# A change to a kernel

A Trainium2 kernel in Tile. Each change is traced through the code before it is run; then its result is given, and at the end why.

## The kernel

This version passes the check below.

~~~python
from contextlib import ExitStack
import concourse.bass as bass
import concourse.tile as tile
from concourse import mybir
from concourse.masks import make_block_diagonal
from concourse._compat import with_exitstack
F32 = mybir.dt.float32
AF = mybir.ActivationFunctionType
ALU = mybir.AluOpType
AX = mybir.AxisListType
PSUM = bass.MemoryType.PSUM
DRAM = bass.MemoryType.DRAM
P = 128
H = W = 28
HW = H * W
NPAD = (H + 2) * W
K = 16
NCH = 2
NRT = 128
NT = NRT // 4
NQ = NT // 4
PART = 384
NLT = NQ * 9 // 4
ROWS = 9 * NCH
GN_EPS = 1e-5
BN_EPS = 1e-5
S_MIN, S_MAX = 1e-26, 1e32
ONE = ROWS
SUM = 9
PXT = ((0, 384), (384, 400))
MAXED = (0,)
LEAN = 0.2
REACH = 5.0
SHIFT = 25.0
def chan(rt, j):
    return rt + NRT * j
def prow(j, s):
    return 9 * j + 3 * (s % 3) + s // 3
def ctile(i, t):
    return (i + t) % 4
def places():
    first = [chan(rt, j) for m in MAXED for rt in range(16 * m, 16 * m + 16) for j in range(NCH)]
    return first + [c for c in range(NCH * NRT) if c not in first]
@with_exitstack
def kernel_body(
    ctx: ExitStack,
    tc: tile.TileContext,
    x: bass.AP,
    wd1: bass.AP,
    cw1: bass.AP,
    ws1: bass.AP,
    cent2: bass.AP,
    cw2: bass.AP,
    wsub2: bass.AP,
    sorting: bass.AP,
    where: bass.AP,
    nhalf: bass.AP,
    consts: bass.AP,
    vec: bass.AP,
    se_w1: bass.AP,
    se_b1: bass.AP,
    se_w2: bass.AP,
    out: bass.AP,
):
    nc = tc.nc
    B, C, _ = x.shape
    NB = C // P
    RED = se_w1.shape[1]
    const = ctx.enter_context(tc.tile_pool(name="const", bufs=1))
    dram = ctx.enter_context(tc.tile_pool(name="dram", bufs=1, space=DRAM))
    small = ctx.enter_context(tc.tile_pool(name="small", bufs=3))
    p_acc = ctx.enter_context(tc.tile_pool(name="p_acc", bufs=1, space=PSUM))
    p_ring = ctx.enter_context(tc.tile_pool(name="p_ring", bufs=1, space=PSUM))
    gmat = const.tile([P, P], F32, name="gmat")
    make_block_diagonal(nc, gmat, 8)
    ctx.enter_context(tc.manual_schedule())
    ring = [p_ring.tile([P, 2, 512], F32, name=f"pair{i}") for i in range(3)]
    turn = [0]
    def pair():
        turn[0] += 1
        return ring[turn[0] % 3]
    def bank():
        return pair()[:, 0]
    def free_bank(o):
        return p_acc.tile([P, 512], F32, tag=f"acc{o}", name=f"acc{o}")
    def spare():
        return ring[(turn[0] + 1) % 3][:, 1]
    def view(t, off, dims):
        return bass.AP(t.tensor, t.offset + off, [list(d) for d in dims])
    d_pat = [dram.tile([NRT * ROWS, HW], F32, name=f"pat{i}") for i in range(4)]
    nc.scalar.preload_act_table_set("natural_log_exp_and_others")
    xpool = ctx.enter_context(tc.tile_pool(name="xpool", bufs=2))
    xs = {}
    def load_x(b, xb, eng=nc.gpsimd):
        t = xpool.tile([P, NB, HW], F32, tag="xt", name="xt")
        eng.dma_start(t, xb.rearrange("(b p) n -> p b n", p=P))
        xs[b] = t
    load_x(0, x[0], nc.sync)
    def load(ap, name):
        t = const.tile(list(ap.shape), F32, name=name)
        nc.sync.dma_start(t, ap)
        return t
    vecs = load(vec, "vecs")
    c2_sb = const.tile([P, NB, K * 9], F32, name="c2_sb")
    nc.sync.dma_start(c2_sb, cent2.rearrange("(b p) m -> p b m", p=P))
    hpool = ctx.enter_context(tc.tile_pool(name="hpool", bufs=1))
    sort_sb = hpool.tile([P, NB * HW], F32, tag="y", name="sort_sb")
    n_in = sorting.shape[1]
    nc.sync.dma_start(sort_sb[:, :n_in], sorting)
    ident, ranks = sort_sb[:, :P], sort_sb[:, P + 2 * C : P + 3 * C]
    number = sort_sb[:, n_in - NB : n_in]
    earlier = sort_sb[:, P : P + 2 * C].rearrange("p (b c) -> p b c", b=NB)
    perm = sort_sb[:, n_in : n_in + NB * C].rearrange("p (b c) -> p b c", b=NB)
    nhalf_sb = load(nhalf, "nhalf_sb")
    wd = [load(wd1, "wd0"), const.tile([P, NT, 32], F32, name="wd1")]
    pts = [const.tile([P, 4, 400], F32, name=f"pt{i}") for i in range(6)]
    def ones_row(t):
        nc.sync.dma_start(t[ONE::32], view(consts, 0, [[0, 4], [0, 4], [1, 400]]))
    for t in pts[:3]:
        ones_row(t)
    raw = [t.rearrange("p a n -> p (a n)")[:, :1536].rearrange("p (i b m) -> p i b m", i=2, b=NB) for t in pts[3:]]
    for i in range(NLT * P // PART):
        nc.sync.dma_start(raw[i // 2][:, i % 2], ws1[:, i * PART : (i + 1) * PART].rearrange("(b p) m -> p b m", p=P))
    cw = [const.tile([P, NT, 32], F32, name=f"cw{l}") for l in range(2)]
    def load_codes(l):
        nc.sync.dma_start(cw[l], (cw1, cw2)[l])
    ws = [const.tile([P, NLT, C], F32, name=f"ws{l}") for l in range(2)]
    nc.gpsimd.memset(wd[1], 0.0)
    w1_sb = const.tile([P, NB, RED], F32, name="w1_sb")
    nc.sync.dma_start(w1_sb, se_w1.rearrange("(b p) r -> p b r", p=P))
    w2_sb = load(se_w2, "w2_sb")
    b1_sb = const.tile([RED, 1], F32, name="b1_sb")
    nc.sync.dma_start(b1_sb, se_b1.rearrange("(p o) -> p o", o=1))
    ims = [const.tile([P, NB, NPAD], F32, name=f"im{l}") for l in range(2)]
    sides = {dx: const.tile([P, NB, NPAD], F32, name=f"side{dx}") for dx in (0, 2)}
    def rows(t):
        return t.rearrange("p b (r w) -> p b r w", w=W)
    for t in ims + list(sides.values()):
        nc.vector.memset(rows(t)[:, :, 0 :: H + 1], 0.0)
    for dx, col in ((0, 0), (2, W - 1)):
        nc.vector.memset(rows(sides[dx])[:, :, 1 : H + 1, col : col + 1], 0.0)
    nc.vector.tensor_scalar_mul(gmat, gmat, 1.0 / 8.0)
    mhalf = const.tile([P, NB], F32, name="mhalf")
    nc.vector.memset(mhalf, -0.5)
    ones_sq = const.tile([P, P], F32, name="ones_sq")
    nc.vector.memset(ones_sq, 1.0)
    for t in ring:
        nc.vector.memset(t[:, :, 400:416], 1.0)
    totals = [const.tile([P, 13 * 8], F32, name=f"total{i}") for i in range(2)]
    for t in totals:
        nc.gpsimd.memset(t, 0.0)
    nb2_sb = const.tile([P, NB], F32, name="nb2_sb")
    nc.vector.tensor_scalar_mul(nb2_sb, vecs[:, :, 8], -1.0)
    def rsqrt(dst, src, eps, n):
        t = small.tile([P, n], F32, name="rs_t")
        nc.gpsimd.tensor_scalar(t, src, eps, None, op0=ALU.add)
        nc.gpsimd.tensor_tensor(dst, t, mhalf[:, :n], ALU.pow)
    bn = []
    def bn_setup():
        for l in range(2):
            ga, be, mu, va = (vecs[:, :, 4 * l + i] for i in range(4))
            sc = const.tile([P, NB], F32, name=f"bnsc{l}")
            sh = const.tile([P, NB], F32, name=f"bnsh{l}")
            rsqrt(sc, va, BN_EPS, NB)
            nc.vector.tensor_mul(sc, sc, ga)
            nc.vector.tensor_mul(sh, mu, sc)
            nc.vector.tensor_sub(sh, be, sh)
            bn.append((sc, sh))
    def scratch(n):
        return kpool.tile([P, 13, 64], F32, tag="k", name="scratch").rearrange("p i m -> p (i m)")[:, :n]
    bar = const.tile([P, NB, 9], F32, name="bar")
    c2_less = const.tile([P, NB, 10 * K], F32, name="c2_less")
    def lessen_codes():
        less = c2_less.rearrange("p b (s k) -> p b s k", k=K)
        for b in range(NB):
            nc.vector.tensor_sub(
                less[:, b, :9], c2_sb[:, b].rearrange("p (k s) -> p s k", s=9), bar[:, b].unsqueeze(2).to_broadcast([P, 9, K])
            )
        sq = scratch(NB * K * 9)
        nc.vector.tensor_mul(sq, c2_sb.rearrange("p b m -> p (b m)"), c2_sb.rearrange("p b m -> p (b m)"))
        nc.vector.tensor_reduce(less[:, :, 9], sq.rearrange("p (b k s) -> p b k s", b=NB, s=9), axis=AX.X, op=ALU.add)
        nc.vector.tensor_scalar(less[:, :, 9], less[:, :, 9], -0.5, -SHIFT / 2, op0=ALU.mult, op1=ALU.add)
    def sort_keys():
        sc, sh = bn[0]
        key = small.tile([P, NB], F32, name="key")
        by_tap = c2_sb.rearrange("p b (k s) -> p b s k", s=9)
        mean, way = (small.tile([P, NB, 9], F32, name=f"c2_{v}") for v in ("mean", "way"))
        nc.vector.tensor_reduce(mean, by_tap, axis=AX.X, op=ALU.add)
        nc.vector.tensor_reduce(way, by_tap, axis=AX.X, op=ALU.max)
        nc.vector.tensor_scalar_mul(mean, mean, 1.0 / K)
        nc.vector.tensor_sub(way, way, mean)
        nc.vector.tensor_reduce(key, way, axis=AX.X, op=ALU.add)
        nc.vector.scalar_tensor_tensor(bar, way, LEAN, mean, op0=ALU.mult, op1=ALU.add)
        t = small.tile([P, NB], F32, name="key_t")
        nc.vector.tensor_scalar_mul(t, sc, -1.0)
        nc.vector.tensor_max(t, t, sc)
        nc.vector.scalar_tensor_tensor(t, t, REACH, sh, op0=ALU.mult, op1=ALU.add)
        nc.vector.tensor_mul(key, key, t)
        ps = bank()
        for b in range(NB):
            dg = scratch(P)
            nc.vector.tensor_scalar_mul(dg, ident, key[:, b : b + 1])
            nc.tensor.matmul(ps[:, b * P : (b + 1) * P], lhsT=ones_sq, rhs=dg, start=True, stop=True)
        row = epool.tile([P, 2, 416], F32, tag="e", name="row")[:, 0, :C]
        nc.vector.tensor_copy(row, ps[:, :C])
        return row
    def sort_ranks(row):
        own = small.tile([P, NB], F32, name="key_own")
        rank = small.tile([P, NB], F32, name="rank")
        for b in range(NB):
            dg = scratch(P)
            nc.vector.tensor_mul(dg, row[:, b * P : (b + 1) * P], ident)
            nc.vector.tensor_reduce(own[:, b : b + 1], dg, axis=AX.X, op=ALU.add)
            gt = scratch(C)
            eq = scratch(C)
            nc.vector.scalar_tensor_tensor(eq, row, own[:, b : b + 1], earlier[:, b], op0=ALU.is_equal, op1=ALU.mult)
            nc.vector.scalar_tensor_tensor(gt, row, own[:, b : b + 1], eq, op0=ALU.is_gt, op1=ALU.add)
            nc.vector.tensor_reduce(rank[:, b : b + 1], gt, axis=AX.X, op=ALU.add)
            nc.vector.tensor_scalar(perm[:, b], ranks, rank[:, b : b + 1], None, op0=ALU.is_equal)
    order = const.tile([P, NB], F32, name="order")
    def sort_bn():
        both = small.tile([P, NB, 3], F32, name="bn_both")
        for i, v in enumerate((*bn[0], number)):
            nc.vector.tensor_copy(both[:, :, i], v)
        ps = bank()
        for v in range(NB):
            for b in range(NB):
                nc.tensor.matmul(
                    ps[:, 3 * v : 3 * v + 3], lhsT=perm[:, b, v * P : (v + 1) * P], rhs=both[:, b],
                    start=(b == 0), stop=(b == NB - 1),
                )
        for i, v in enumerate((*bn[0], order)):
            nc.vector.tensor_copy(v, ps[:, i : 3 * NB : 3])
    def sort_ws1(i):
        t = raw[i // 2][:, i % 2]
        for j in range(PART // P):
            ps = free_bank((i + j) % 2)
            for b in range(NB):
                nc.tensor.matmul(
                    ps[:, :C], lhsT=t[:, b, j * P : (j + 1) * P], rhs=perm[:, b], start=(b == 0), stop=(b == NB - 1)
                )
            w = ws[0][:, i * PART // P + j]
            if j == 1:
                nc.vector.tensor_copy(w, ps[:, :C])
            else:
                nc.scalar.copy(w, ps[:, :C])
    d_c2 = [dram.tile([C, m], F32, name=f"dc2{i}") for i, m in enumerate((9 * K, 10 * K))]
    def sort_c2(i):
        rhs, d = (c2_sb, c2_less)[i], d_c2[i]
        m = rhs.shape[2]
        t = scratch(NB * m).rearrange("p (b m) -> p b m", b=NB)
        for v in range(NB):
            ps = free_bank(v)
            for b in range(NB):
                nc.tensor.matmul(
                    ps[:, :m], lhsT=perm[:, b, v * P : (v + 1) * P], rhs=rhs[:, b], start=(b == 0), stop=(b == NB - 1)
                )
            nc.scalar.copy(t[:, v], ps[:, :m])
        nc.gpsimd.dma_start(view(d, 0, [[m, P], [P * m, NB], [1, m]]), t)
    def place_wd2(j, s):
        m = 10 * K
        nc.sync.dma_start(
            wd[1][prow(j, s) if s < 9 else ONE :: 32, :, K * j : K * j + K],
            view(d_c2[1], NRT * j * m + s * K, [[m, 4], [4 * m, NT], [1, K]]),
        )
    def place_cw2(c, t, j):
        i, m = (c - t) % 4, K * 9
        p = 32 * c + K * j
        nc.sync.dma_start(
            cw[1][p : p + K, t::4, K * j : K * j + 9],
            view(d_c2[0], (NRT * j + 4 * t + i) * m, [[9, K], [16 * m, NQ], [1, 9]]),
        )
    src = const.tile([P, NLT], mybir.dt.uint32, name="src")
    wh = []
    def load_where():
        t = tpool.tile([P, 832], F32, tag="z", name="where")[:, : where.shape[1]]
        nc.sync.dma_start(t, where)
        wh.append(t)
    def scale_rows():
        t = wh[0]
        by = small.tile([P, NB, NLT], F32, name="row_by", bufs=1)
        for b in range(NB):
            nc.vector.tensor_scalar_mul(by[:, b], t[:, 4 * P : 4 * P + NLT], order[:, b : b + 1])
        wh.append(by)
    def find_rows():
        by, t = wh.pop(), wh.pop()
        ps = bank()[:, :NLT]
        for c0, c1, part in ((0, 2 * NQ, 0), (2 * NQ, NLT, 1)):
            for b in range(NB):
                nc.tensor.matmul(
                    ps[:, c0:c1], lhsT=t[:, (2 * part + b) * P : (2 * part + b + 1) * P], rhs=by[:, b, c0:c1],
                    start=(b == 0), stop=(b == NB - 1),
                )
        nc.vector.tensor_scalar(
            src[:, : 2 * NQ], ps[:, : 2 * NQ], 9.0, t[:, 4 * P + NLT : 4 * P + NLT + 1], op0=ALU.mult, op1=ALU.add
        )
        nc.vector.tensor_scalar(src[:, 2 * NQ :], ps[:, 2 * NQ :], 9.0, 8.0, op0=ALU.mult, op1=ALU.add)
    def fetch_ws2(g):
        nc.gpsimd.indirect_dma_start(
            out=ws[1][:, g], out_offset=None, in_=wsub2.rearrange("c (s o) -> (c s) o", s=9),
            in_offset=bass.IndirectOffsetOnAxis(ap=src[:, g : g + 1], axis=0),
        )
    squares = []
    def square_codes():
        wf = wd[0].rearrange("p t m -> p (t m)")
        for c0 in range(0, NT * 32, 384):
            n = min(384, NT * 32 - c0)
            sq = tpool.tile([P, 832], F32, tag="z", name="sq")[:, :n]
            nc.gpsimd.tensor_tensor(sq, wf[:, c0 : c0 + n], wf[:, c0 : c0 + n], ALU.mult)
            squares.append((c0, n, sq))
    def setup_codes():
        wf = wd[0].rearrange("p t m -> p (t m)")
        for c0, n, sq in squares:
            ps = bank()
            nc.tensor.matmul(ps[:, :n], lhsT=nhalf_sb, rhs=sq, start=True, stop=True)
            nc.vector.tensor_add(wf[:, c0 : c0 + n], wf[:, c0 : c0 + n], ps[:, :n])
    tpool = ctx.enter_context(tc.tile_pool(name="tpool", bufs=3))
    epool = ctx.enter_context(tc.tile_pool(name="epool", bufs=4))
    npool = ctx.enter_context(tc.tile_pool(name="npool", bufs=2))
    kpool = ctx.enter_context(tc.tile_pool(name="kpool", bufs=3))
    qpool = ctx.enter_context(tc.tile_pool(name="qpool", bufs=3))
    spool = ctx.enter_context(tc.tile_pool(name="spool", bufs=2))
    gst = {}
    nrm = {}
    def gn_stats(b, k, i):
        if (k, i) == (0, 0):
            gst[b] = small.tile([P, NB, 2], F32, name="gn_mv"), small.tile([P, NB, 2, 6], F32, name="gn_st")
        mv, st = gst[b]
        nc.vector.bn_stats(st[:, k, i, :], xs[b][:, k, i * (HW // 2) : (i + 1) * (HW // 2)])
        if i == 1:
            nc.vector.bn_aggr(mv[:, k, :], st[:, k])
    def gn_mean(b):
        mv, _ = gst[b]
        ps = spare()[:, : 2 * NB]
        nc.tensor.matmul(ps, lhsT=gmat, rhs=mv.rearrange("p b t -> p (b t)"), start=True, stop=True)
        gm = small.tile([P, NB, 2], F32, name="gn_gm", bufs=6)
        nc.scalar.copy(gm.rearrange("p b t -> p (b t)"), ps)
        dv = small.tile([P, NB], F32, name="gn_dv")
        nc.gpsimd.tensor_sub(dv, mv[:, :, 0], gm[:, :, 0])
        nc.gpsimd.tensor_mul(dv, dv, dv)
        gst[b] = gm, dv
    def gn_var(b):
        gm, dv = gst.pop(b)
        ps = spare()[:, :NB]
        nc.tensor.matmul(ps, lhsT=gmat, rhs=dv, start=True, stop=True)
        var = small.tile([P, NB], F32, name="gn_var")
        nc.scalar.copy(var, ps)
        nc.gpsimd.tensor_add(var, var, gm[:, :, 1])
        rstd = small.tile([P, NB], F32, name="gn_rstd", bufs=6)
        rsqrt(rstd, var, GN_EPS, NB)
        nb = small.tile([P, NB], F32, name="gn_nb", bufs=6)
        nc.gpsimd.tensor_mul(nb, gm[:, :, 0], rstd)
        nc.gpsimd.tensor_scalar(nb, nb, -1.0, None, op0=ALU.mult)
        nrm[b] = rstd, nb
    def gn_apply(b, k):
        rstd, nb = nrm[b]
        nc.scalar.activation(
            ims[0][:, k, W : W + HW], xs[b][:, k], AF.Identity, bias=nb[:, k : k + 1], scale=rstd[:, k : k + 1]
        )
        if k == NB - 1:
            xs.pop(b)
    def shift(l, dx, k):
        img, to = rows(ims[l])[:, k, 1 : H + 1], rows(sides[dx])[:, k, 1 : H + 1]
        if dx == 0:
            nc.scalar.copy(to[:, :, 1:W], img[:, :, 0 : W - 1])
        else:
            nc.scalar.copy(to[:, :, 0 : W - 1], img[:, :, 1:W])
    STEPS = [(dx, k, h) for h in range(2) for dx in (1, 0, 2) for k in range(NB)]
    def to_pat(l, i, pat, px=0, n=HW, eng=nc.gpsimd):
        dx, k, h = STEPS[i]
        p0, m = P // 2 * h, P // 2
        v = (ims[l] if dx == 1 else sides[dx])[p0 : p0 + m, k, px:]
        eng.dma_start(
            view(pat, (ROWS * p0 + 9 * k + 3 * dx) * HW + px, [[ROWS * HW, m], [HW, 3], [1, n]]),
            bass.AP(v.tensor, v.offset, [list(v.ap[0]), [W, 3], [1, n]]),
        )
    ys = {}
    se = {}
    def se_hidden(b):
        _, ysum = ys[b]
        ps = spare()[:, :1]
        n = 0
        for k in range(NB):
            for i in range(2):
                nc.tensor.matmul(
                    ps[0:RED], lhsT=w1_sb[:, k, :], rhs=ysum[:, k, i : i + 1],
                    start=(n == 0), stop=(n == 2 * NB - 1),
                )
                n += 1
        hid = small.tile([RED, 1], F32, name="se_hid")
        nc.scalar.activation(hid, ps[0:RED], AF.Relu, bias=b1_sb, scale=1.0 / HW)
        se[b] = hid
    def se_gate(b):
        hid = se.pop(b)
        ps = spare()[:, :NB]
        for k in range(NB):
            nc.tensor.matmul(
                ps[:, k : k + 1], lhsT=w2_sb[:, k * P : (k + 1) * P], rhs=hid, start=True, stop=True
            )
        gt = small.tile([P, NB], F32, name="se_gt")
        for k in range(NB):
            nc.scalar.activation(
                gt[:, k : k + 1], ps[:, k : k + 1], AF.Exp, bias=nb2_sb[:, k : k + 1], scale=-1.0
            )
        se[b] = gt
    def se_scale(b):
        gt = se[b]
        nc.vector.tensor_scalar_add(gt, gt, 1.0)
        nc.vector.reciprocal(gt, gt)
        se[b] = gt
    def half(k, i):
        return slice(None), k, slice(i * (HW // 2), (i + 1) * (HW // 2))
    def gate(b, k, i):
        gt, nb = se[b], nrm[b][1]
        y = ys[b][0][half(k, i)]
        nc.scalar.activation(y, y, AF.Identity, bias=nb[:, k : k + 1], scale=gt[:, k : k + 1])
    def finish(b, k, i):
        y, xt = ys[b][0][half(k, i)], xs[b][half(k, i)]
        rstd, _ = nrm[b]
        nc.vector.scalar_tensor_tensor(y, xt, rstd[:, k : k + 1], y, op0=ALU.mult, op1=ALU.add)
    def relu(b, k, i):
        y = ys[b][0][half(k, i)]
        nc.scalar.activation(y, y, AF.Relu)
    def residual(b, k, i):
        y = ys[b][0][half(k, i)]
        nc.gpsimd.tensor_add(y, y, xs[b][half(k, i)])
    def relu_residual(b, k, i):
        y = ys[b][0][half(k, i)]
        nc.vector.scalar_tensor_tensor(y, y, 0.0, xs[b][half(k, i)], op0=ALU.max, op1=ALU.add)
    def store(b, ob, eng=nc.gpsimd):
        eng.dma_start(ob.rearrange("(b p) n -> p b n", p=P), ys.pop(b)[0])
        for d in (se, nrm, xs):
            d.pop(b)
    def normed(k, i):
        return ims[0][:, k, W + i * (HW // 2) : W + (i + 1) * (HW // 2)]
    def gate_norm(b, k, i):
        y, gt = ys[b][0][half(k, i)], se[b]
        nc.vector.scalar_tensor_tensor(y, y, gt[:, k : k + 1], normed(k, i), op0=ALU.mult, op1=ALU.add)
    def gate_only(b, k, i):
        y, gt = ys[b][0][half(k, i)], se[b]
        nc.scalar.activation(y, y, AF.Identity, scale=gt[:, k : k + 1])
    def add_norm(b, k, i):
        y = ys[b][0][half(k, i)]
        nc.gpsimd.tensor_add(y, y, normed(k, i))
    def store_part(b, ob, k, i):
        v = slice(i * (HW // 2), (i + 1) * (HW // 2))
        nc.sync.dma_start(ob[k * P : (k + 1) * P, v], ys[b][0][:, k, v])
    def patches(u, tile):
        px, n = u["px"]
        pt = pts[tile]
        for i in range(4):
            nc.sync.dma_start(
                pt[32 * i : 32 * i + ROWS, :, :n],
                view(u["pat"], (16 * u["m"] + i) * ROWS * HW + px, [[HW, ROWS], [4 * ROWS * HW, 4], [1, n]]),
            )
        u["pt"] = pt
    def logits(u):
        rows = ONE + 1
        l, n = u["l"], u["px"][1]
        ps = [pair(), pair()]
        for t in range(4):
            for i in range(4):
                c = 32 * ctile(i, t)
                nc.tensor.matmul(
                    ps[t // 2][c : c + 32, t % 2, :n],
                    lhsT=wd[l][32 * i : 32 * i + rows, 4 * u["m"] + t, :],
                    rhs=u["pt"][32 * i : 32 * i + rows, t, :n],
                    start=True, stop=True,
                )
        u["lg"] = ps
    def blocks(u):
        return (u["px"][1] + 31) // 32
    def a_turn(u):
        nb = blocks(u)
        u["z"] = []
        for ps in u.pop("lg"):
            z = tpool.tile([P, 832], F32, tag="z", name="z")
            nc.vector.transpose(z[:, : 64 * nb].rearrange("p (t m) -> p t m", t=2), ps[:, :, : 32 * nb])
            u["z"].append(z[:, : 64 * nb])
    def by_code(z):
        return z.rearrange("p (g k) -> p g k", k=K)
    def a_max(u, v):
        mx = small.tile([P, 52], F32, name="mx")[:, : 4 * blocks(u)]
        nc.vector.tensor_reduce(mx, by_code(u["z"][v]), axis=AX.X, op=ALU.max)
        u["mx", v] = mx
    def a_less(u, v):
        z, mx = by_code(u["z"][v]), u.pop(("mx", v))
        nc.gpsimd.tensor_tensor(z, z, mx.unsqueeze(2).to_broadcast(list(z.shape)), ALU.subtract)
    def e_tile():
        return epool.tile([P, 2, 416], F32, tag="e", name="e")
    def a_back(u, v):
        e = e_tile()
        z = u["z"][v]
        nc.vector.transpose(e[:, :, : 32 * blocks(u)], z.rearrange("p (t m) -> p t m", t=2))
        u.setdefault("e", []).append(e)
    def a_exp(u):
        n = u["px"][1]
        u.pop("z")
        for e in u["e"]:
            nc.scalar.activation(e[:, :, :n], e[:, :, :n], AF.Exp, scale=2.0)
    def b_exp(u):
        n = u["px"][1]
        u["e"] = []
        for ps in u.pop("lg"):
            e = e_tile()
            nc.scalar.activation(e[:, :, :n], ps[:, :, :n], AF.Exp, scale=2.0)
            u["e"].append(e)
    def b_num(u):
        l, n = u["l"], u["px"][1]
        es = u.pop("e")
        u["nm"] = [pair(), pair()]
        for t in range(4):
            for i in range(4):
                c = 32 * ctile(i, t)
                nc.tensor.matmul(
                    u["nm"][t // 2][32 * i : 32 * i + 32, t % 2, :n],
                    lhsT=cw[l][c : c + 32, 4 * u["m"] + t, :],
                    rhs=es[t // 2][c : c + 32, t % 2, :n],
                    start=True, stop=True,
                )
    def b_turn(u):
        nb = blocks(u)
        nt = npool.tile([P, 13, 4, 32], F32, tag="nt", name="nt")
        for v, ps in enumerate(u.pop("nm")):
            nc.vector.transpose(
                nt[:, :nb, 2 * v : 2 * v + 2].rearrange("p b t r -> p t b r"),
                ps[:, :, : 32 * nb].rearrange("p t (b r) -> p t b r", r=32),
            )
        rc = small.tile([P, 104], F32, name="rc")
        u["nt"] = nt[:, :nb].rearrange("p b t (j r) -> p (b t j) r", j=2)
        nc.vector.reciprocal(rc[:, : 8 * nb], u["nt"][:, :, SUM])
        u["rc"] = rc[:, : 8 * nb]
    tails = {}
    def c_scale(u):
        nb, m = blocks(u), u["m"]
        key = u["key"], m // 4
        nt, rc = u.pop("nt"), u.pop("rc")
        q = kpool.tile([P, 13, 64], F32, tag="k", name="k")
        nc.gpsimd.tensor_tensor(
            q[:, :nb].rearrange("p b (a s) -> p (b a) s", s=8), nt[:, :, :8],
            rc.unsqueeze(2).to_broadcast([P, 8 * nb, 8]), ALU.mult,
        )
        if m % 4 == 0:
            tails[key] = spool.tile([P, 13, 32], F32, tag="tail", name="tail")
        nc.gpsimd.tensor_tensor(
            tails[key][:, :nb, 8 * (m % 4) : 8 * (m % 4) + 8],
            nt[:, :, 8].rearrange("p (b a) -> p b a", a=8), rc.rearrange("p (b a) -> p b a", a=8), ALU.mult,
        )
        if not u["maxed"]:
            for t, v in zip(totals, (nt[:, :, SUM], rc)):
                nc.gpsimd.tensor_add(t[:, : 8 * nb], t[:, : 8 * nb], v)
        u["k"] = q
    def c_turn(u):
        nb, m = blocks(u), u["m"]
        q = qpool.tile([P, 2, 416], F32, tag="q", name="q")
        nc.vector.transpose(
            q[:, :, : 32 * nb].rearrange("p h (b r) -> p h b r", r=32),
            u.pop("k")[:, :nb].rearrange("p b (h r) -> p h b r", h=2),
        )
        u["q"] = [q[:, 0], q[:, 1]]
        if m % 4 == 3:
            q = spool.tile([P, 416], F32, tag="qt", name="qt")
            nc.vector.transpose(q[:, : 32 * nb], tails.pop((u["key"], m // 4))[:, :nb].rearrange("p b r -> p (b r)"))
            u["q"].append(q)
    accs = {}
    def c_look(u, o, h):
        l, m, n = u["l"], u["m"], u["px"][1]
        key = u["key"], o
        first, last = (m, h) == (0, 0), (m, h) == (NQ - 1, 2)
        if first:
            accs[key] = p_acc.tile([P, 512], F32, tag=f"acc{o}", name=f"acc{o}")
        nc.tensor.matmul(
            accs[key][:, :n], lhsT=ws[l][:, 2 * m + h if h < 2 else 2 * NQ + m // 4, o * P : (o + 1) * P],
            rhs=u["q"][h][:, :n], start=first, stop=last,
        )
        if last:
            evacuate(u, o, accs.pop(key))
    def evacuate(u, o, acc):
        l, b, pi = u["l"], u["b"], u["pi"]
        px, n = u["px"]
        sc, sh = bn[l]
        if l == 0:
            nc.scalar.activation(
                ims[1][:, o, W + px : W + px + n], acc[:, :n], AF.Relu,
                bias=sh[:, o : o + 1], scale=sc[:, o : o + 1],
            )
        else:
            if b not in ys:
                y = hpool.tile([P, NB, HW], F32, tag="y", name="y")
                ysum = small.tile([P, NB, 2], F32, name="ysum")
                ys[b] = y, ysum
            y, ysum = ys[b]
            nc.scalar.activation(
                y[:, o, px : px + n], acc[:, :n], AF.Identity,
                bias=sh[:, o : o + 1], scale=sc[:, o : o + 1], accum_out=ysum[:, o, pi : pi + 1],
            )
    LC = 4
    LOOKS = [(m, o, h) for m in range(NQ) for o in range(2) for h in range(3 if m % 4 == 3 else 2)]
    LOGITS, LOAD, MOVE, EXP, LOOK_A, NUM, TURN, SMALL, LOOK_B, MAX, LOOK_C, TURN_BACK, REST = range(13)
    class Plan:
        def __init__(self, step, lead, lb, eng=nc.gpsimd):
            self.eng = eng
            self.step = step
            self.lead = lead
            self.lb = lb
            self.ns = len(PXT) * NQ * step
            self.lc = LC if step == 1 else 3
            self.end = self.ns + self.lc * step
            self.jobs = {}
            self.tiles = []
            self.loads = []
            self.bare = set()
        def at(self, slot, pos, f, *a):
            self.jobs.setdefault((slot, pos), []).append((f, a))
        def emit(self):
            free = [-99] * len(pts)
            for slot, last, u in sorted(self.loads, key=lambda v: v[:2]):
                tile = free.index(min(free))
                assert free[tile] <= slot
                free[tile] = last
                self.at(slot, LOAD, patches, u, tile)
            for n0, of in self.tiles:
                slots = [n0 + (self.lc + q) * self.step for q in range(NQ)]
                more = [2 if s in self.bare else 1 if (s, MAX) in self.jobs else 0 for s in slots]
                k, room = 0, len(LOOKS) - sum(more)
                for q, s in enumerate(slots):
                    n = (q + 1) * room // NQ - q * room // NQ + more[q]
                    a, b = (n - 4, n - 2) if (s, MAX) in self.jobs else (n - n // 2, n)
                    for i, (m, o, h) in enumerate(LOOKS[k : k + n]):
                        self.at(s, LOOK_A if i < a else LOOK_B if i < b else LOOK_C, c_look, of[m], o, h)
                    k += n
            for key in sorted(self.jobs):
                for f, a in self.jobs[key]:
                    f(*a)
        def stage(self, l, b, pat, s0, maxed):
            at = self.at
            for pi, px in enumerate(PXT):
                n0 = s0 + pi * NQ * self.step
                of = []
                for m in range(NQ):
                    s = n0 + m * self.step
                    u = {"l": l, "b": b, "pi": pi, "px": px, "pat": pat, "key": (l, b, pi), "m": m, "maxed": m in maxed}
                    of.append(u)
                    if m in maxed:
                        a = s - self.lb
                        self.loads.append((a - self.lead, a, u))
                        at(a, MAX, logits, u)
                        at(a, MAX, a_turn, u)
                        for v in range(2):
                            at(a + 1 + v, TURN_BACK, a_max, u, v)
                            at(a + 2 + v, REST, a_less, u, v)
                        at(s - 1, TURN_BACK, a_back, u, 0)
                        at(s, EXP, a_back, u, 1)
                        at(s, EXP, a_exp, u)
                        self.bare.add(s)
                    else:
                        self.loads.append((s - self.lead, s, u))
                        at(s, LOGITS, logits, u)
                        at(s, EXP, b_exp, u)
                    at(s + 1, NUM, b_num, u)
                    at(s + 1, TURN, b_turn, u)
                    at(s + 1, TURN, c_scale, u)
                    at(s + 2, TURN_BACK, c_turn, u)
                self.tiles.append((n0, of))
        def prep(self, l, pat, t):
            for i, dx in enumerate((0, 2)):
                for k in range(NB):
                    self.at(t + 2 * i + k, REST, shift, l, dx, k)
            for i in range(len(STEPS)):
                self.at(t + i, REST, to_pat, l, i, pat, 0, HW, self.eng)
        def prep_near(self, l, pat, t):
            for i, dx in enumerate((0, 2)):
                for k in range(NB):
                    self.at(t + i, REST, shift, l, dx, k)
            step = {v: i for i, v in enumerate(STEPS)}
            put = lambda s, dx, k, h, px: self.at(s, REST, to_pat, l, step[dx, k, h], pat, *PXT[px])
            if l == 0:
                for i in range(len(STEPS)):
                    put(t + i // 3 if i < 6 else t - 1 + i // 2, *STEPS[i], 0)
                late = [(dx, k, h, 1) for h in range(2) for dx in ((1, 0, 2), (0, 2, 1))[h] for k in range(NB)]
                for i, v in enumerate(late):
                    put(t + 5 + i // 2, *v)
                return
            first = [(dx, k, 0, 0) for dx in (1, 0, 2) for k in range(NB)]
            image = [(1, k, h, px) for h, px in ((0, 1), (1, 0), (1, 1)) for k in range(NB)]
            sides = [(dx, k, 0, 1) for dx in (0, 2) for k in range(NB)]
            sides += [(dx, k, 1, px) for dx in (0, 2) for px in range(2) for k in range(NB)]
            for i, v in enumerate(first):
                put(t + i // 3, *v)
            for i, v in enumerate(image):
                put(t + 2 + i // 2, *v)
            for i, v in enumerate(sides):
                put(t + 5 + i // 2, *v)
        def norm(self, b, t, first=None):
            for n, (k, i) in enumerate((k, i) for k in range(NB) for i in range(2)):
                self.at(t - 8 + n if first is None else first + n // 2, REST, gn_stats, b, k, i)
            self.at(t - 3, SMALL, gn_mean, b)
            self.at(t - 1, SMALL, gn_var, b)
            for k in range(NB):
                self.at(t + k, REST, gn_apply, b, k)
        def close_last(self, b, ob, te):
            self.at(te, SMALL, se_hidden, b)
            self.at(te + 1, SMALL, se_gate, b)
            at = lambda *a: self.at(te + 1, REST, *a)
            at(se_scale, b)
            at(gate_only, b, 0, 0)
            at(add_norm, b, 0, 0)
            at(relu, b, 0, 0)
            at(residual, b, 0, 0)
            for k, i in ((0, 1), (1, 0), (1, 1)):
                at(gate_norm, b, k, i)
                at(relu_residual, b, k, i)
            for k, i in ((0, 1), (1, 0), (0, 0), (1, 1)):
                at(store_part, b, ob, k, i)
        def close(self, b, ob, te, pace):
            self.at(te, SMALL, se_hidden, b)
            self.at(te + 1, SMALL, se_gate, b)
            self.at(te + 1, REST, se_scale, b)
            for n, (k, i) in enumerate((k, i) for k in range(NB) for i in range(2)):
                self.at(te + 2 + n // max(pace, 2), REST, gate, b, k, i)
                self.at(te + 3 + n // pace, REST, finish, b, k, i)
                if pace == 4 and n % 2:
                    self.at(te + 4, REST, relu_residual, b, k, i)
                else:
                    self.at(te + 4 + n // pace, REST, relu, b, k, i)
                    self.at(te + (4 if pace == 4 else 5 + n // pace), REST, residual, b, k, i)
            self.at(te + 5 + 3 // pace, REST, store, b, ob, self.eng)
    good = small.tile([P, 2], F32, name="good")
    def watch():
        for i, lim in enumerate((S_MAX, 1.0 / S_MIN)):
            t = small.tile([P, 1], F32, name="ext")
            nc.vector.tensor_reduce(t, totals[i], axis=AX.X, op=ALU.max)
            nc.vector.tensor_scalar(good[:, i : i + 1], t, lim, None, op0=ALU.is_le)
    NS = len(PXT) * NQ
    stages = [(0, 0)]
    for b in range(B):
        if b + 1 < B:
            stages.append((0, b + 1))
        stages.append((1, b))
    def pat_of(l, b):
        return d_pat[2 * l + b % 2]
    for k in range(NB):
        for i in range(2):
            gn_stats(0, k, i)
    bn_setup()
    gn_mean(0)
    gn_var(0)
    row = sort_keys()
    square_codes()
    sort_ranks(row)
    setup_codes()
    for k in range(NB):
        gn_apply(0, k)
    for i, (dx, k, h) in enumerate(STEPS[: len(STEPS) // 2]):
        if dx != 1:
            shift(0, dx, k)
        to_pat(0, i, d_pat[0], *PXT[0], eng=nc.gpsimd if dx == 0 else nc.sync)
    sort_ws1(0)
    sort_bn()
    lessen_codes()
    plan = Plan(1, 3, 5)
    for si, (l, b) in enumerate(stages):
        t = si * NS
        plan.stage(l, b, pat_of(l, b), t, () if l == 0 else MAXED)
        if l == 0 and b >= 1:
            n0 = {1: 9, 2: 24}.get(b, t - 2 * NS + 1)
            if b == 1:
                plan.at(0, REST, load_x, b, x[b], nc.sync)
            else:
                plan.at(n0 - 11, REST, load_x, b, x[b])
            plan.norm(b, n0, 3 if b == 1 else None)
            if b == 1:
                plan.prep_near(0, pat_of(0, b), 10)
            else:
                plan.prep(0, pat_of(0, b), {2: 33, 3: 57}.get(b, t - 2 * NS + 3))
        if l == 1:
            if b in (0, B - 1):
                plan.prep_near(1, pat_of(1, b), t - NS + LC + (1 if b == 0 else 0))
            else:
                plan.prep(1, pat_of(1, b), 45 if b == 1 else t - 2 * NS + LC + 1)
            plan.at(t + NS, REST, load_x, b, x[b])
            if b < B - 1:
                plan.close(b, out[b], t + NS + LC, 1 if b < B - 2 else 4)
            else:
                plan.at(t + NS + LC - 1, REST, watch)
                plan.at(t + NS + LC - 1, REST, nc.gpsimd.drain)
                plan.close_last(b, out[b], t + NS + LC)
    plan.at(-1, REST, load_codes, 0)
    for i in range(len(STEPS) // 2, len(STEPS)):
        plan.at(-1, REST, to_pat, 0, i, d_pat[0], *PXT[0], nc.sync)
    for i in range(len(STEPS)):
        plan.at(1 + i // 3 if i < 6 else i // 2, REST, to_pat, 0, i, d_pat[0], *PXT[1])
    for i, (slot, pos) in enumerate(((-1, REST), (-1, REST), (0, LOOK_A), (0, LOOK_B), (1, LOOK_B))):
        plan.at(slot, pos, sort_ws1, i + 1)
    for i in range(3):
        plan.at(i - 1, REST, ones_row, pts[3 + i])
    plan.at(3, REST, load_codes, 1)
    for i in range(2):
        plan.at(2 + i, LOOK_B, sort_c2, i)
    plan.at(2, REST, load_where)
    plan.at(4, REST, scale_rows)
    plan.at(6, SMALL, find_rows)
    for g in range(NLT):
        plan.at(8 + g * 4 // 3, REST, fetch_ws2, g)
    for i, (j, s) in enumerate((j, s) for j in range(NCH) for s in range(10)):
        plan.at(6 + i // 3, REST, place_wd2, j, s)
    for i, (j, c, t) in enumerate((j, c, t) for j in range(NCH) for c in range(4) for t in range(4)):
        plan.at(12 + i // 2, REST, place_cw2, c, t, j)
    plan.emit()
    ps = bank()
    nc.tensor.matmul(ps[0:1, 0:2], lhsT=ones_sq[:, 0:1], rhs=good, start=True, stop=True)
    count = small.tile([1, 1], F32, name="count")
    nc.vector.tensor_reduce(count, ps[0:1, 0:2], axis=AX.X, op=ALU.add)
    bad = small.tile([1, 1], mybir.dt.int32, name="bad")
    nc.vector.tensor_scalar(bad, count, -1.0, 2.0 * P, op0=ALU.mult, op1=ALU.add)
    flag = nc.values_load(bad[0:1, 0:1])
    with tc.If(flag > 0):
        with tc.For_i(0, B) as bi:
            load_x("g", x[bass.ds(bi, 1)].rearrange("o c n -> (o c) n"), nc.sync)
            plan = Plan(8, 3, 5, nc.sync)
            plan.norm("g", 4)
            plan.prep(0, d_pat[0], 8)
            s0 = 32
            plan.stage(0, "g", d_pat[0], s0, range(NQ))
            plan.prep(1, d_pat[2], s0 + plan.end)
            s1 = s0 + plan.end + 24
            plan.stage(1, "g", d_pat[2], s1, range(NQ))
            plan.at(s1 + plan.end - 4, REST, load_x, "g", x[bass.ds(bi, 1)].rearrange("o c n -> (o c) n"), nc.sync)
            plan.close("g", out[bass.ds(bi, 1)].rearrange("o c n -> (o c) n"), s1 + plan.end, 1)
            plan.emit()
_NAMES = ("L0_conv_centroids1", "L0_conv_centroids2"), ("L0_conv_wsub1", "L0_conv_wsub2")
def _lay_out(inputs):
    import numpy as np
    f = lambda n: np.asarray(inputs[n], dtype=np.float32)
    x = f("x")
    bsz, ch = x.shape[:2]
    arrays = {"in_x": x.reshape(bsz, ch, -1)}
    for l in range(2):
        cent, wsub = f(_NAMES[0][l]), f(_NAMES[1][l])
        wd = np.zeros((P, NT, 32), np.float32)
        cw = np.zeros((P, NT, 32), np.float32)
        ws = np.zeros((P, NLT, ch), np.float32)
        for rt in range(NRT):
            t, i = divmod(rt, 4)
            m, t4 = divmod(t, 4)
            for j in range(NCH):
                c, p = chan(rt, j), 32 * ctile(i, t) + K * j
                cw[p : p + K, t, K * j + SUM] = 1.0
                if l == 1:
                    continue
                for s in range(9):
                    wd[32 * i + prow(j, s), t, K * j : K * j + K] = cent[c, :, s]
                    cw[p : p + K, t, K * j + s] = cent[c, :, s]
                    if s < 8:
                        ws[32 * i + 16 * (t4 % 2) + 8 * j + s, 2 * m + t4 // 2] = wsub[c, s]
                    else:
                        ws[32 * i + 8 * (m % 4) + 2 * t4 + j, 2 * NQ + m // 4] = wsub[c, s]
        if l == 1:
            arrays["in_cent2"], arrays["in_cw2"], arrays["in_wsub2"] = cent.reshape(ch, -1), cw, wsub.reshape(ch, -1)
            continue
        arrays["in_wd1"], arrays["in_cw1"], arrays["in_ws1"] = wd, cw, ws.transpose(2, 1, 0).reshape(ch, -1)
    c = np.arange(ch)
    ranks = np.zeros(ch, np.float32)
    ranks[places()] = c
    earlier = (c[None, :] < c[:, None]).astype(np.float32)
    number = np.arange(P, dtype=np.float32)[:, None]
    arrays["in_sorting"] = np.concatenate(
        [np.eye(P, dtype=np.float32), earlier[:P], earlier[P:], np.tile(ranks, (P, 1)), number, number + P], 1
    )
    where = np.zeros((P, 4 * P + NLT + 1), np.float32)
    for rt in range(NRT):
        t, i = divmod(rt, 4)
        m, t4 = divmod(t, 4)
        for j in range(NCH):
            r = 32 * i + 16 * (t4 % 2) + 8 * j
            where[rt, j * P + r : j * P + r + 8] = 1.0
            where[rt, (2 + j) * P + 32 * i + 8 * (m % 4) + 2 * t4 + j] = 1.0
        where[rt, 4 * P + 2 * m + t4 // 2] = where[rt, 4 * P + 2 * NQ + m // 4] = 1.0
    where[:, 4 * P + NLT] = np.arange(P) % 8
    arrays["in_where"] = where
    nhalf = np.zeros((P, P), np.float32)
    for i in range(4):
        nhalf[32 * i : 32 * i + 32, 32 * i + ONE] = -0.5
    arrays["in_nhalf"] = nhalf
    arrays["in_consts"] = np.ones((1, HW), np.float32)
    names = [f"L0_conv_bn{l}_{v}" for l in "12" for v in ("gamma", "beta", "mean", "var")] + ["L0_conv_se_b2"]
    arrays["in_vec"] = np.stack([f(n).reshape(-1, P).T for n in names], axis=2)
    for n in ("se_w1", "se_b1", "se_w2"):
        arrays["in_" + n] = f("L0_conv_" + n)
    return {n: np.ascontiguousarray(a) for n, a in arrays.items()}, x.shape
def kernel(**inputs):
    import concourse.bacc as _bacc
    import concourse.tile as _tile
    from concourse import mybir as _mybir
    from concourse.bass_utils import run_bass_kernel_spmd as _run
    nc = _bacc.Bacc("TRN2", target_bir_lowering=False, num_devices=1)
    arrays, shape = _lay_out(inputs)
    args = [nc.dram_tensor(n, a.shape, _mybir.dt.from_np(a.dtype), kind="ExternalInput").ap() for n, a in arrays.items()]
    flat = arrays["in_x"].shape
    args.append(nc.dram_tensor("out_0_dram", flat, _mybir.dt.float32, kind="ExternalOutput").ap())
    with _tile.TileContext(nc) as tc:
        kernel_body(tc, *args)
    r = _run(nc, [arrays], core_ids=[0])
    return r.results[0]["out_0_dram"].reshape(shape)
~~~

## The check

Each version is built for the chip and then run in the instruction-level simulator with its race detector on. The run must end, and the outputs must be finite and agree with the reference within bounds. A version can fail by a data race, a semaphore race, a deadlock, NaN or inf, wrong values, a read of memory that it has not written, or a refusal by the build. The simulator fills memory that was never written with NaN and refuses most reads of bytes that still belong to an earlier tile. Tile gives a tile its slot at its first write; tiles of one tag take their slots in the order in which the code first writes them, while other ready work may be reordered; a deadlock over slots is found when the kernel is built.

## Change 1, to the kernel above

~~~diff
--- before.py
+++ after.py
@@ -71,8 +71,6 @@
     small = ctx.enter_context(tc.tile_pool(name="small", bufs=3))
     p_acc = ctx.enter_context(tc.tile_pool(name="p_acc", bufs=1, space=PSUM))
     p_ring = ctx.enter_context(tc.tile_pool(name="p_ring", bufs=1, space=PSUM))
-    gmat = const.tile([P, P], F32, name="gmat")
-    make_block_diagonal(nc, gmat, 8)
     ctx.enter_context(tc.manual_schedule())
     ring = [p_ring.tile([P, 2, 512], F32, name=f"pair{i}") for i in range(3)]
     turn = [0]
@@ -128,9 +126,10 @@
     nc.gpsimd.memset(wd[1], 0.0)
     w1_sb = const.tile([P, NB, RED], F32, name="w1_sb")
     nc.sync.dma_start(w1_sb, se_w1.rearrange("(b p) r -> p b r", p=P))
-    w2_sb = load(se_w2, "w2_sb")
-    b1_sb = const.tile([RED, 1], F32, name="b1_sb")
-    nc.sync.dma_start(b1_sb, se_b1.rearrange("(p o) -> p o", o=1))
+    w2_sb = const.tile([P, NB, RED], F32, name="w2_sb")
+    nc.sync.dma_start(w2_sb, se_w2.rearrange("(b p) r -> p b r", p=P))
+    b1_sb = const.tile([P, RED], F32, name="b1_sb")
+    nc.sync.dma_start(b1_sb, view(se_b1, 0, [[0, P], [1, RED]]))
     ims = [const.tile([P, NB, NPAD], F32, name=f"im{l}") for l in range(2)]
     sides = {dx: const.tile([P, NB, NPAD], F32, name=f"side{dx}") for dx in (0, 2)}
     def rows(t):
@@ -139,8 +138,10 @@
         nc.vector.memset(rows(t)[:, :, 0 :: H + 1], 0.0)
     for dx, col in ((0, 0), (2, W - 1)):
         nc.vector.memset(rows(sides[dx])[:, :, 1 : H + 1, col : col + 1], 0.0)
-    nc.vector.tensor_scalar_mul(gmat, gmat, 1.0 / 8.0)
-    mhalf = const.tile([P, NB], F32, name="mhalf")
+    mhalf = const.tile([P, 4], F32, name="mhalf")
+    mvs = [const.tile([P, 64], F32, name=f"mv{i}") for i in range(2)]
+    for t in mvs:
+        nc.vector.memset(t, 0.0)
     nc.vector.memset(mhalf, -0.5)
     ones_sq = const.tile([P, P], F32, name="ones_sq")
     nc.vector.memset(ones_sq, 1.0)
@@ -324,34 +325,41 @@
     nrm = {}
     def gn_stats(b, k, i):
         if (k, i) == (0, 0):
-            gst[b] = small.tile([P, NB, 2], F32, name="gn_mv"), small.tile([P, NB, 2, 6], F32, name="gn_st")
+            gst[b] = mvs[b % 2 if b != "g" else 0], small.tile([P, NB, 2, 6], F32, name="gn_st")
         mv, st = gst[b]
         nc.vector.bn_stats(st[:, k, i, :], xs[b][:, k, i * (HW // 2) : (i + 1) * (HW // 2)])
         if i == 1:
-            nc.vector.bn_aggr(mv[:, k, :], st[:, k])
+            nc.vector.bn_aggr(mv[:, k::32], st[:, k])
+    def by_group(t):
+        return t.rearrange("p (g c) -> p g c", c=8)
     def gn_mean(b):
         mv, _ = gst[b]
-        ps = spare()[:, : 2 * NB]
-        nc.tensor.matmul(ps, lhsT=gmat, rhs=mv.rearrange("p b t -> p (b t)"), start=True, stop=True)
-        gm = small.tile([P, NB, 2], F32, name="gn_gm", bufs=6)
-        nc.scalar.copy(gm.rearrange("p b t -> p (b t)"), ps)
-        dv = small.tile([P, NB], F32, name="gn_dv")
-        nc.gpsimd.tensor_sub(dv, mv[:, :, 0], gm[:, :, 0])
-        nc.gpsimd.tensor_mul(dv, dv, dv)
-        gst[b] = gm, dv
+        t = small.tile([P, 64], F32, name="gn_t")
+        nc.vector.transpose(t, mv)
+        m, v = by_group(t[:, :32]), by_group(t[:, 32:])
+        gm = small.tile([P, 4], F32, name="gn_gm")
+        nc.vector.tensor_reduce(gm, m, axis=AX.X, op=ALU.add)
+        nc.gpsimd.tensor_scalar(gm, gm, 1.0 / 8.0, None, op0=ALU.mult)
+        nc.gpsimd.tensor_tensor(m, m, gm.unsqueeze(2).to_broadcast([P, 4, 8]), ALU.subtract)
+        nc.gpsimd.tensor_mul(m, m, m)
+        nc.gpsimd.tensor_add(v, v, m)
+        gst[b] = gm, v
     def gn_var(b):
-        gm, dv = gst.pop(b)
-        ps = spare()[:, :NB]
-        nc.tensor.matmul(ps, lhsT=gmat, rhs=dv, start=True, stop=True)
-        var = small.tile([P, NB], F32, name="gn_var")
-        nc.scalar.copy(var, ps)
-        nc.gpsimd.tensor_add(var, var, gm[:, :, 1])
-        rstd = small.tile([P, NB], F32, name="gn_rstd", bufs=6)
-        rsqrt(rstd, var, GN_EPS, NB)
-        nb = small.tile([P, NB], F32, name="gn_nb", bufs=6)
-        nc.gpsimd.tensor_mul(nb, gm[:, :, 0], rstd)
-        nc.gpsimd.tensor_scalar(nb, nb, -1.0, None, op0=ALU.mult)
-        nrm[b] = rstd, nb
+        gm, v = gst[b]
+        var = small.tile([P, 4], F32, name="gn_var")
+        nc.vector.tensor_reduce(var, v, axis=AX.X, op=ALU.add)
+        nc.gpsimd.tensor_scalar(var, var, 1.0 / 8.0, None, op0=ALU.mult)
+        rstd = small.tile([P, 4], F32, name="gn_rstd")
+        rsqrt(rstd, var, GN_EPS, 4)
+        back = small.tile([P, 64], F32, name="gn_back")
+        nc.gpsimd.tensor_copy(by_group(back[:, :32]), rstd.unsqueeze(2).to_broadcast([P, 4, 8]))
+        nc.gpsimd.tensor_mul(gm, gm, rstd)
+        nc.gpsimd.tensor_scalar(by_group(back[:, 32:]), gm.unsqueeze(2).to_broadcast([P, 4, 8]), -1.0, None, op0=ALU.mult)
+        gst[b] = back
+    def gn_back(b):
+        t = small.tile([P, 64], F32, name="gn_nrm", bufs=6)
+        nc.vector.transpose(t, gst.pop(b))
+        nrm[b] = t[:, :NB], t[:, 32 : 32 + NB]
     def gn_apply(b, k):
         rstd, nb = nrm[b]
         nc.scalar.activation(
@@ -376,31 +384,31 @@
         )
     ys = {}
     se = {}
+    def se_sums(b):
+        _, ysum = ys[b]
+        mean = small.tile([P, NB], F32, name="se_mean")
+        part = small.tile([P, RED], F32, name="se_part")
+        nc.vector.tensor_add(mean, ysum[:, :, 0], ysum[:, :, 1])
+        nc.vector.tensor_scalar_mul(part, w1_sb[:, 0], mean[:, 0:1])
+        for k in range(1, NB):
+            nc.vector.scalar_tensor_tensor(part, w1_sb[:, k], mean[:, k : k + 1], part, op0=ALU.mult, op1=ALU.add)
+        se[b] = part
     def se_hidden(b):
-        _, ysum = ys[b]
-        ps = spare()[:, :1]
-        n = 0
-        for k in range(NB):
-            for i in range(2):
-                nc.tensor.matmul(
-                    ps[0:RED], lhsT=w1_sb[:, k, :], rhs=ysum[:, k, i : i + 1],
-                    start=(n == 0), stop=(n == 2 * NB - 1),
-                )
-                n += 1
-        hid = small.tile([RED, 1], F32, name="se_hid")
-        nc.scalar.activation(hid, ps[0:RED], AF.Relu, bias=b1_sb, scale=1.0 / HW)
-        se[b] = hid
+        ps = spare()[:, :RED]
+        nc.tensor.matmul(ps, lhsT=ones_sq, rhs=se[b], start=True, stop=True)
+        se[b] = ps
     def se_gate(b):
-        hid = se.pop(b)
-        ps = spare()[:, :NB]
-        for k in range(NB):
-            nc.tensor.matmul(
-                ps[:, k : k + 1], lhsT=w2_sb[:, k * P : (k + 1) * P], rhs=hid, start=True, stop=True
-            )
+        hid = small.tile([P, RED], F32, name="se_hid")
+        nc.vector.scalar_tensor_tensor(hid, se[b], 1.0 / HW, b1_sb, op0=ALU.mult, op1=ALU.add)
+        prod = small.tile([P, NB, RED], F32, name="se_prod")
+        nc.vector.scalar_tensor_tensor(
+            prod, hid.unsqueeze(1).to_broadcast([P, NB, RED]), 0.0, w2_sb, op0=ALU.max, op1=ALU.mult
+        )
         gt = small.tile([P, NB], F32, name="se_gt")
+        nc.vector.tensor_reduce(gt, prod, axis=AX.X, op=ALU.add)
         for k in range(NB):
             nc.scalar.activation(
-                gt[:, k : k + 1], ps[:, k : k + 1], AF.Exp, bias=nb2_sb[:, k : k + 1], scale=-1.0
+                gt[:, k : k + 1], gt[:, k : k + 1], AF.Exp, bias=nb2_sb[:, k : k + 1], scale=-1.0
             )
         se[b] = gt
     def se_scale(b):
@@ -694,13 +702,15 @@
         def norm(self, b, t, first=None):
             for n, (k, i) in enumerate((k, i) for k in range(NB) for i in range(2)):
                 self.at(t - 8 + n if first is None else first + n // 2, REST, gn_stats, b, k, i)
-            self.at(t - 3, SMALL, gn_mean, b)
-            self.at(t - 1, SMALL, gn_var, b)
+            self.at(t - 4 if first is None else first + 1, REST, gn_mean, b)
+            self.at(t - 3, REST, gn_var, b)
+            self.at(t - 1, REST, gn_back, b)
             for k in range(NB):
                 self.at(t + k, REST, gn_apply, b, k)
         def close_last(self, b, ob, te):
+            self.at(te, EXP, se_sums, b)
             self.at(te, SMALL, se_hidden, b)
-            self.at(te + 1, SMALL, se_gate, b)
+            self.at(te + 1, EXP, se_gate, b)
             at = lambda *a: self.at(te + 1, REST, *a)
             at(se_scale, b)
             at(gate_only, b, 0, 0)
@@ -713,8 +723,9 @@
             for k, i in ((0, 1), (1, 0), (0, 0), (1, 1)):
                 at(store_part, b, ob, k, i)
         def close(self, b, ob, te, pace):
+            self.at(te, EXP, se_sums, b)
             self.at(te, SMALL, se_hidden, b)
-            self.at(te + 1, SMALL, se_gate, b)
+            self.at(te + 1, EXP, se_gate, b)
             self.at(te + 1, REST, se_scale, b)
             for n, (k, i) in enumerate((k, i) for k in range(NB) for i in range(2)):
                 self.at(te + 2 + n // max(pace, 2), REST, gate, b, k, i)
@@ -745,6 +756,7 @@
     bn_setup()
     gn_mean(0)
     gn_var(0)
+    gn_back(0)
     row = sort_keys()
     square_codes()
     sort_ranks(row)
@@ -885,8 +897,9 @@
     arrays["in_consts"] = np.ones((1, HW), np.float32)
     names = [f"L0_conv_bn{l}_{v}" for l in "12" for v in ("gamma", "beta", "mean", "var")] + ["L0_conv_se_b2"]
     arrays["in_vec"] = np.stack([f(n).reshape(-1, P).T for n in names], axis=2)
-    for n in ("se_w1", "se_b1", "se_w2"):
+    for n in ("se_w1", "se_b1"):
         arrays["in_" + n] = f("L0_conv_" + n)
+    arrays["in_se_w2"] = f("L0_conv_se_w2").T
     return {n: np.ascontiguousarray(a) for n, a in arrays.items()}, x.shape
 def kernel(**inputs):
     import concourse.bacc as _bacc
~~~

### Trace

1. The diff, hunk by hunk.
 - `gmat` and `make_block_diagonal` go.
 - `w2_sb` becomes [P, NB, RED]; `b1_sb` becomes [P, RED], a broadcast load.
 - `mhalf` widens to [P, 4]; two const tiles `mv0`, `mv1` [P, 64] are zeroed on the Vector engine.
 - `gn_stats` writes `mv[:, k::32]`. `gn_mean` and `gn_var` work by transpose and grouped sums. `gn_back` is new. Small tags are `gn_t`, `gn_gm` (3 slots), `gn_var`, `gn_rstd` (3), `gn_back`, `gn_nrm` (6).
 - `se_sums` is new; `se_hidden` leaves its sum in a `spare()` PSUM bank; `se_gate` reads that bank. New small tags are `se_mean`, `se_part`, `se_prod`.
 - `norm`, `close`, `close_last` and the prologue get new positions.
 - `in_se_w2` is transposed on the host.

2. GroupNorm values. `mv[:, k::32]` over 64 columns gives columns k and 32+k: mean and variance. The blockwise transpose gives `t[32i+k, c]` = mean of channel 128k+32i+c, and the variance 32 columns on. Groups of 8 in 32 columns make `gm` [P, 4]. `v` becomes variance plus squared deviation, summed and divided by 8, which equals the old average. Rows with k of 2 or more come from the memset zeros, so their variance is 0 and rstd is about 316, finite. The transpose back puts rstd in columns 0:2 and the shift in 32:34, which `nrm[b] = t[:, :NB], t[:, 32 : 32 + NB]` picks. Closed.

3. Is anything read before it is written? The memset of `mvs` stands before `gn_stats(0, ...)`. `back` is filled in both halves before `gn_back`. `mhalf[:, :4]` is fully set to -0.5. For b=1, stats are at slots 3,3,4,4 and `gn_mean` at 4 REST is appended after them; `gn_var` is at 6, `gn_back` at 8, apply at 9. For "g", t=4: stats at -4..-1, mean 0, var 1, back 3, apply 4. Closed by the append order in `norm`.

4. Operand legality. `se_gate`'s first instruction takes one PSUM input (`se[b]`) and `b1_sb` in SBUF; the Trainium skill's PSUM page allows one tensor input from PSUM. The Pool operations of the new norm touch SBUF only. The matmul with `ones_sq` has K=128 and RED columns in one bank. `in_se_w2` is now [C, RED], matching its rearrange. No fault here.

5. Does the SE sum in PSUM survive until its reader? `se_hidden` at (te, SMALL) writes `ring[(turn+1)%3][:, 1]`, columns 0:RED. `se_gate` at (te+1, EXP) reads it. For b=0, stage (1,0) starts at 32, so te = 32+16+4 = 52. At (53, LOGITS), before EXP, the unit m=5 of the stage that starts at 48 runs `ps = [pair(), pair()]`; its first `pair()` is exactly `ring[(turn+1)%3]`, since nothing calls `pair()` between (52, SMALL) and (53, LOGITS). With t=1 the four matmuls write `[c : c + 32, 1, :n]` for all four c. The sum is overwritten by logits over all 128 partitions before it is read. Dependencies follow program order, so the read is ordered but returns logits. The old code evacuated the bank inside `se_hidden`. The gates of every b < B-1 come from wrong, finite numbers. A value fault if the kernel is built and run. `close_last` and the "g" path have no later `logits`, so they are clean.

6. Space: is there room for the new small tags? The passing code is close to full, so it is added up per partition with 32-byte padding, RED=16 assumed (RED is not printed).
 Const after: vecs 96, c2_sb 1152, nhalf 512, wd 8192, pts 6·6400=38400, cw 8192, ws 2·18432=36864, w1 128, w2 128, b1 64, ims 13440, sides 13440, mhalf 32, mvs 512, ones_sq 512, totals 832, nb2 32, bn 128, bar 96, c2_less 1280, order 32, src 96. Sum 124160.
 Pools: xpool 12544, hpool 6272, tpool 9984, epool 13312, npool 13312, kpool 9984, qpool 9984, spool 6656. Sum 82048.

7. Small after: gn_st 288, gn_t 768, gn_gm 96, gn_var 96, gn_rstd 96, gn_back 768, gn_nrm 6·256=1536, rs_t 96, se_mean 96, se_part 192, se_hid 192, se_prod 384, se_gt 96, ysum 96, which is 4800. The rest, unchanged: key, key_t, key_own, rank 384, bn_both 96, c2_mean and c2_way 576, row_by 160, mx 672, rc 1248, good 96, ext 96, count and bad 192, which is 3520. Sum 8320. Total: 124160 + 82048 + 8320 = 214528.

8. The limit: the Trainium skill's SBUF page gives 224 KiB active less 16 KiB of descriptor scratch, about 208 KiB, here taken as 212992 bytes. The total is 1536 above it. Cross-check on the passing code: const gains gmat 512 and w2 1024, b1 32 and loses the new 704, giving 125024. Its group of GN and SE small tags is gn_mv 96, gn_st 288, gn_gm 192, gn_dv 96, gn_var 96, gn_rstd 192, gn_nb 192, rs_t 96, se_hid 96, se_gt 96, ysum 96 = 1536, so small is 5056. Total 212128, which fits with 864 bytes spare. The net growth is 2400 bytes, more than the spare.

9. Sensitivity. With RED=8 the total falls by 544 to 213984, still over. If tags used once reserved only one slot, about 900 bytes go, leaving about 213600 at RED=16, still over. Without any padding at RED=16 the sum is about 213070, still over. All these pools stay open until the end by `ctx.enter_context`, so none shares space with another. The finding leans on exact allocator rounding, but most readings point over the limit.

10. Slot order: `gn_nrm` keeps 6 slots as `gn_rstd` did. `gn_gm` and `gn_rstd` are dead after `gn_var`, so 3 slots suffice. No cycle.

11. Weighing. The build meets the space fault first: 214528 bytes against about 208 KiB, where the old version had 864 bytes left. If the allocator's limit were a little looser, the overwritten SE sum of step 5 gives wrong gates for every batch but the last. A pass would need both the sum to fit and the corrupted gates to stay within the bounds. The forecast is a refusal for lack of SBUF space, with wrong values as the second candidate.

Verdict before the run: the build refuses it (chance of passing: 4 in 100).

### Result

The version was refused by the build.

~~~text
ValueError: Not enough space for pool "spool" with 6.5 kb per partition, max_allocated=0 in MemoryType.SB. There was 4.84375 kb per partition left
  Pool allocated at kernel.py:323
  line 915, in kernel: kernel_body(tc, *args)
~~~

## Trying a fix

Steps 6 to 8 found this fault. The message's 6.5 kb for `spool` is 6656 bytes and its 4.84375 kb is 4960, so 1696 are missing, against 1536 in the trace. The three-slot `gn_t` and `gn_back` and six-slot `gn_nrm` carry it. Step 5's PSUM reuse also needs its cure.

~~~diff
--- before.py
+++ after.py
@@ -326,5 +326,5 @@
     def gn_stats(b, k, i):
         if (k, i) == (0, 0):
-            gst[b] = mvs[b % 2 if b != "g" else 0], small.tile([P, NB, 2, 6], F32, name="gn_st")
+            gst[b] = mvs[b % 2 if b != "g" else 0], small.tile([P, NB, 2, 6], F32, name="gn_st", bufs=1)
         mv, st = gst[b]
         nc.vector.bn_stats(st[:, k, i, :], xs[b][:, k, i * (HW // 2) : (i + 1) * (HW // 2)])
@@ -335,5 +335,5 @@
     def gn_mean(b):
         mv, _ = gst[b]
-        t = small.tile([P, 64], F32, name="gn_t")
+        t = small.tile([P, 64], F32, name="gn_t", bufs=1)
         nc.vector.transpose(t, mv)
         m, v = by_group(t[:, :32]), by_group(t[:, 32:])
@@ -352,5 +352,5 @@
         rstd = small.tile([P, 4], F32, name="gn_rstd")
         rsqrt(rstd, var, GN_EPS, 4)
-        back = small.tile([P, 64], F32, name="gn_back")
+        back = small.tile([P, 64], F32, name="gn_back", bufs=1)
         nc.gpsimd.tensor_copy(by_group(back[:, :32]), rstd.unsqueeze(2).to_broadcast([P, 4, 8]))
         nc.gpsimd.tensor_mul(gm, gm, rstd)
@@ -358,5 +358,5 @@
         gst[b] = back
     def gn_back(b):
-        t = small.tile([P, 64], F32, name="gn_nrm", bufs=6)
+        t = small.tile([P, 64], F32, name="gn_nrm", bufs=4)
         nc.vector.transpose(t, gst.pop(b))
         nrm[b] = t[:, :NB], t[:, 32 : 32 + NB]
@@ -397,9 +397,10 @@
         ps = spare()[:, :RED]
         nc.tensor.matmul(ps, lhsT=ones_sq, rhs=se[b], start=True, stop=True)
-        se[b] = ps
+        hid = small.tile([P, RED], F32, name="se_hid", bufs=1)
+        nc.vector.scalar_tensor_tensor(hid, ps, 1.0 / HW, b1_sb, op0=ALU.mult, op1=ALU.add)
+        se[b] = hid
     def se_gate(b):
-        hid = small.tile([P, RED], F32, name="se_hid")
-        nc.vector.scalar_tensor_tensor(hid, se[b], 1.0 / HW, b1_sb, op0=ALU.mult, op1=ALU.add)
-        prod = small.tile([P, NB, RED], F32, name="se_prod")
+        hid = se[b]
+        prod = small.tile([P, NB, RED], F32, name="se_prod", bufs=1)
         nc.vector.scalar_tensor_tensor(
             prod, hid.unsqueeze(1).to_broadcast([P, NB, RED]), 0.0, w2_sb, op0=ALU.max, op1=ALU.mult
~~~

`gn_t` and `gn_back` give back 512 bytes each, `gn_nrm` 512 and `gn_st` 192: 1728 against 1696 missing, with `se_hid` and `se_prod` as further margin. The single-slot tags are used by one batch at a time. `gn_nrm` holds at most four live batches: batch 4 is written at slot 80, after batch 0's last `finish` at 58. `se_hidden` now empties its bank before the next `pair()`. Allocator rounding and an unseen numeric fault remain. Chance of passing: 82 in 100.

The patched version passed the check.

The pass confirms that the freed slots outweigh the 1696 missing bytes and that no tag deadlocks; the patched version was not run on a chip. It cures the space fault and keeps the new GroupNorm and gate. It gives up slot rotation on five tags and two `gn_nrm` slots. Reading `ps` inside `se_hidden` follows from the order of `pair()` calls, but no run tested that hunk alone.

## Why change 1 failed

Each tag of a pool that stays open reserves its padded tile size times `bufs`, and the Trainium skill's SBUF page bounds the sum. Before the change no GroupNorm tag of `small` held more than 24 columns per slot, so their many slots fitted. The second rule is program order: a `spare()` bank holds its value only until `pair()` comes round, and the old `se_hidden` copied it out first.

On a chip. The build refuses this version, so no program exists and nothing reaches a chip.

The trace in hindsight. Steps 6 to 8 decided it. Step 8 is false in "The total is 1536 above it": the message gives 1696, so 160 bytes are missing from the sum or the limit is lower by that much; which one is not shown. For the same reason "fits with 864 bytes spare", repeated in step 11 as "864 bytes left", becomes 704 if the growth of 2400 holds. The listed terms of steps 6 and 7 recount correctly, but rest on RED=16, which is not printed. The message settles the doubt of step 9 about rounding. The second fault, step 5, recounts correctly: `logits` at slot 53 takes the bank written at slot 52. No run shows its values. The patched version lacks it, because `hid` is computed from the bank inside `se_hidden`.

To carry over. When a change adds or widens tiles in a nearly full SBUF, multiply each tag's padded bytes by its `bufs` and add up the whole. When it leaves a result in a `spare()` bank across slots, look for a `pair()` or another `spare()` whose user writes that bank before the reader.
